# A change to a kernel

A Trainium2 kernel in raw Bass. Each change is traced through the code before it is run; then its result is given, and at the end why.

## The inputs

The reference program's inputs, by name, type and shape:

~~~text
x: float32 [3125, 128]
src: int32 [100000]
dst: int32 [100000]
edge_type_200: int32 [100000]
edge_weight1: float32 [100000, 1]
L0_gnn_V1: float32 [8, 128, 128]
L0_gnn_comp1: float32 [200, 8]
L0_gnn_loop1: float32 [128, 128]
L0_gnn_bias1: float32 [128]
L0_gnn_V2: float32 [8, 128, 128]
L0_gnn_comp2: float32 [200, 8]
L0_gnn_loop2: float32 [128, 128]
L0_gnn_bias2: float32 [128]
L1_gnn_W1: float32 [128, 128]
L1_gnn_b1: float32 [128]
L1_gnn_W2: float32 [128, 128]
L1_gnn_b2: float32 [128]
~~~

## The kernel

This version passes the check below. Parts that the changes do not touch are left out, as marked.

~~~python
from contextlib import ExitStack
import concourse.bass as bass
import numpy as np
from concourse import mybir
ALU = mybir.AluOpType
ACT = mybir.ActivationFunctionType
AX = mybir.AxisListType
F32, F16, BF16, I32 = mybir.dt.float32, mybir.dt.float16, mybir.dt.bfloat16, mybir.dt.int32
P = 128
N, D, E, R, NB = 3125, 128, 100000, 200, 8
GROUPS = -(-N // P)
LAST_ROWS = N - (GROUPS - 1) * P
# ... lines 13 to 57 left out
ET = 8
ET_CHUNKS = TILES // ET
RH = R // 2
# ... lines 61 to 63 left out
def after(eng, sem, value):
    if isinstance(value, int) and value <= 0:
        return
    eng.wait_ge(sem, value)
# ... lines 68 to 72 left out
    def __init__(self, eng, sem, base=0):
        self.eng, self.sem, self.at, self.count = eng, sem, base, 0
# ... lines 75 to 78 left out
def semaphore(nc, t, ctx, name):
    if t.second_branch and t.numbers:
        return ctx.enter_context(nc.semaphore(name, num=t.numbers.pop()))
    made = ctx.enter_context(nc.semaphore(name))
    if t.first_branch:
        t.numbers.append(made.num)
    return made
# ... lines 86 to 91 left out
def prepare(nc, io, t):
    x, src, dst, norm = io["x"], io["src"], io["dst"], io["edge_weight1"]
    with ExitStack() as ctx:
        sb = lambda n, s, d: ctx.enter_context(nc.sbuf_tensor("pre_" + n, s, d))
        sem = lambda n: ctx.enter_context(nc.semaphore("pre_" + n))
# ... lines 97 to 112 left out
        comp = sb("comp", [RH, 2, 2 * NB], F32)
        rest = sb("rest", [RH, 2, 2 * NB], F32)
# ... lines 115 to 118 left out
        pads_set, consts_set = sem("pads_set"), sem("consts_set")
# ... lines 120 to 137 left out
        def _(sp):
# ... lines 139 to 149 left out
            for l, name in enumerate(("L0_gnn_comp1", "L0_gnn_comp2")):
                for h in range(2):
                    sp.dma_start(comp[:, h, l * NB:(l + 1) * NB], io[name][h * RH:(h + 1) * RH, :]).then_inc(comp_in, 16)
# ... lines 153 to 167 left out
        def _(act):
# ... lines 169 to 171 left out
            def relu(c):
                act.wait_ge(scale_ready, c + 1)
                for g in range(c * XG, (c + 1) * XG):
                    ins = nc.scalar.activation(t.H[:, g, :], t.X[:, g, :], ACT.Relu, bias=shift[:, g:g + 1],
                                               scale=rstd[:, g:g + 1])
# ... lines 177 to 191 left out
        def _(pool):
# ... lines 193 to 197 left out
            g.memset(t.ident[:, :], 0.0).then_inc(consts_set, 1)
            g.memset(t.ones[:, :], 1.0).then_inc(consts_set, 1)
            g.memset(t.zero16[:, :], 0.0).then_inc(consts_set, 1)
            g.memset(t.ones16[:, :], 1.0).then_inc(consts_set, 1)
            g.memset(start[:, :], 0.0).then_inc(consts_set, 1)
            g.memset(half_lo[:, :], 0.0).then_inc(consts_set, 1)
            g.memset(wrong[:, :], 0.0).then_inc(consts_set, 1)
            g.memset(edges[:, :, :], 0.0).then_inc(consts_set, 1)
            pool.wait_ge(consts_set, 8)
            g.affine_select(out=t.ident[:, :], in_=t.ident[:, :], compare_op=ALU.not_equal, fill=1.0, base=0,
                            pattern=[[-1, P]], channel_multiplier=1).then_inc(consts_set, 1)
            pool.wait_ge(consts_set, 9)
            g.tensor_copy(t.ident16[:, :], t.ident[:, :]).then_inc(consts_set, 1)
            io_ = lambda out, pattern, base=0, cm=0: g.iota(out, pattern=pattern, base=base, channel_multiplier=cm,
                                                           allow_small_or_imprecise_dtypes=True).then_inc(consts_set, 1)
            io_(t.iota[:, :], [[1, KEYS]])
            io_(t.iota128[:, :], [[1, P]])
# ... lines 215 to 220 stand in the diff
            io_(copy_base[:, :, 1:CPG, 1], [[P, GROUPS], [0, CPG - 1]], base=-MARGIN + P)
            pool.wait_ge(dst_in, 48)
            g.tensor_copy(dst_f[:, :, :], raw_dst[:, :, :]).then_inc(dstf_ready, 1)
            pool.wait_ge(src_in, 48)
            g.tensor_copy(src_f[:, :, :], raw_src[:, :, :]).then_inc(srcf_ready, 1)
            pool.wait_ge(h_out, GROUPS // XG * 16)
            pool.wait_ge(idx_table_ready, 1)
            for i in range(FIRST_TILES):
                if i % CHUNK == 0 and i >= 2 * CHUNK:
                    pool.wait_ge(t.first_in[i // CHUNK % 2], i // CHUNK // 2 * CHUNK * 16)
                g.indirect_dma_start(t.ring[:, i, :], None, t.h1_dram,
                                     bass.IndirectOffsetOnAxis(ap=t.idx[:, i:i + 1], axis=0)).then_inc(t.first_in[i // CHUNK % 2], 16)
        @block.tensor
        def _(pe):
            m = nc.tensor
            def turn(blocks, ps_pair, done):
                for c in range(RAW):
# ... lines 238 to 243 left out
            pe.wait_ge(consts_set, 5)
# ... lines 245 to 252 left out
        def _(dve):
            v = nc.vector
            k = Chain(dve, ve)
            def finish_scale(c):
                cols = slice(c * XG, (c + 1) * XG)
                dve.wait_ge(sd_ready, c + 1)
                k.link(v.reciprocal(rstd[:, cols], rstd[:, cols]))
                v.scalar_tensor_tensor(out=shift[:, cols], in0=mv[:, cols, 0], scalar=-1.0, in1=rstd[:, cols],
                                       op0=ALU.mult, op1=ALU.mult).then_inc(scale_ready, 1)
            for c in range(GROUPS // XG):
                groups = range(c * XG, (c + 1) * XG)
                dve.wait_ge(x_in[c], 32 if c == GROUPS // XG - 1 else 16)
                for g in groups:
                    ins = v.bn_stats(stats[:, g, :], t.X[:, g, :])
                k.link(ins)
                for g in groups:
                    ins = v.bn_aggr(mv[:, g, :], stats[:, g, :])
                k.link(ins)
                v.tensor_scalar(rstd[:, c * XG:(c + 1) * XG], mv[:, c * XG:(c + 1) * XG, 1], EPS, None, ALU.add).then_inc(var_ready, 1)
                if c:
                    finish_scale(c - 1)
            finish_scale(GROUPS // XG - 1)
            dve.wait_ge(src_t, 1)
            v.tensor_copy(t.idx[:, 0:4 * P], ps_src[0][:, :])
# ... lines 277 to 283 stand in the diff
            dve.wait_ge(dst_t, 1)
            last = dst_f[:, RAW - 1, :]
            k.link(v.scalar_tensor_tensor(out=last, in0=last, scalar=float(PAD_DST - 1), in1=last, op0=ALU.is_lt, op1=ALU.mult))
            k.link(v.tensor_reduce(t_max[:, :], dst_f[:, :, :], AX.X, ALU.max))
            v.tensor_tensor(diag[1][:, :, :], t.ident[:, :].unsqueeze(1).to_broadcast(cols),
                            t_max[:, :].unsqueeze(2).to_broadcast(cols), ALU.mult).then_inc(high_ready, 1)
            k.link(v.tensor_single_scalar(ia[:, :], t.idx[:, :], 7, ALU.logical_shift_right))
            v.tensor_copy(fa[:, :], ia[:, :])
            dve.wait_ge(low_done, 1)
            v.tensor_copy(lowest[:, 0:4 * P], ps_low[0][:, :])
            k.link(v.tensor_copy(lowest[:, 4 * P:TILES], ps_low[1][:, 0:TILES - 4 * P]))
            by_chunk = lambda ap: ap.rearrange("p (c i) -> p c i", i=CHUNK)
            k.link(v.tensor_copy(start[:, 1:CHUNKS], by_chunk(lowest[:, :])[:, 1:CHUNKS, 0]))
            spread = lambda ap, parts: ap.unsqueeze(2).to_broadcast([parts, CHUNKS, CHUNK])
            by_half = lambda ap: ap.rearrange("p (h i) -> p h i", i=HALF)
            k.link(v.tensor_copy(half_lo[:, 1:HALVES], by_half(lowest[:, :])[:, 1:HALVES, 0]))
            k.link(v.scalar_tensor_tensor(out=by_half(n0[:, :]), in0=half_lo[:, 0:HALVES].unsqueeze(2).to_broadcast([P, HALVES, HALF]),
                                          scalar=float(HALF_MAX_AT), in1=by_half(lowest[:, :]), op0=ALU.add, op1=ALU.min))
# ... lines 302 to 305 left out
            v.scalar_tensor_tensor(out=t.key[:, :], in0=fa[:, :], scalar=float(TW), in1=t.rel[:, :], op0=ALU.mult, op1=ALU.add)
# ... lines 307 to 321 left out
            for i in reversed(range(HALF)):
                k.link(v.scalar_tensor_tensor(out=words_f[:, :, 0:2], in0=upper, scalar=float(1 << AT_BITS), in1=fours[:, :, :, i], op0=ALU.mult, op1=ALU.add))
                k.link(v.scalar_tensor_tensor(out=words_f[:, :, 2], in0=halves, scalar=float(1 << HALF_BITS), in1=half_at[:, :, i], op0=ALU.mult, op1=ALU.add))
# ... lines 325 to 351 left out
                                   op0=ALU.add, op1=ALU.is_gt)
            v.tensor_tensor(flags(f + 2, CHUNKS - 1), high_c[:, 0:CHUNKS - 1, CHUNK - 2], begin[:, 1:CHUNKS], ALU.is_ge)
            v.scalar_tensor_tensor(out=flags(f + 3, GROUPS - 1), in0=by_group[:, 0:GROUPS - 1, CPG - 1], scalar=float(-NODES),
                                   in1=nodes32[:, 0:GROUPS - 1, CPG - 1], op0=ALU.add, op1=ALU.is_gt)
            side = wrong[:, (f + 3) * CHUNKS + GROUPS:(f + 3) * CHUNKS + 2 * GROUPS]
            v.scalar_tensor_tensor(out=side, in0=by_group[:, :, 1], scalar=float(NODES), in1=nodes32[:, :, 1], op0=ALU.add, op1=ALU.is_lt)
            v.tensor_single_scalar(wrong[:, 2 * TILES + 4 * CHUNKS - 1:2 * TILES + 4 * CHUNKS], begin[:, CHUNKS - 1:CHUNKS],
                                   float(N - CN), ALU.is_lt)
            half_begin, high_h, n0_h = half_lo[0:1, :], by_half(high), by_half(n0_row)
            f += 4
            v.scalar_tensor_tensor(out=wrong[:, f * CHUNKS:f * CHUNKS + HALVES], in0=high_h[:, :, HALF - 1], scalar=float(1 - TW),
                                   in1=n0_h[:, :, HALF - 1], op0=ALU.add, op1=ALU.is_ge)
            v.scalar_tensor_tensor(out=flags(f + 2, HALVES - 1), in0=half_begin[:, 1:HALVES], scalar=float(-HN),
                                   in1=half_begin[:, 0:HALVES - 1], op0=ALU.add, op1=ALU.is_gt)
            v.tensor_tensor(wrong[:, (f + 4) * CHUNKS:(f + 4) * CHUNKS + CHUNKS - 1], high_c[:, 0:CHUNKS - 1, HALF - 2],
                            half_begin.rearrange("p (c h) -> p c h", h=2)[:, 0:CHUNKS - 1, 1], ALU.is_ge)
            k.link(v.tensor_single_scalar(wrong[:, (f + 5) * CHUNKS - 1:(f + 5) * CHUNKS], half_begin[:, HALVES - 1:HALVES],
                                          float(N - HN), ALU.is_lt))
# ... lines 370 to 375 stand in the diff
            k.link(v.tensor_tensor(rest[:, :, :], rest[:, :, :], t.comp[:, :, 1, :], ALU.subtract))
            k.link(v.tensor_copy(t.comp[:, :, 2, :], rest[:, :, :]))
class Coefficients:
    def __init__(self, nc, io, t, ctx, name):
        self.nc, self.io, self.t = nc, io, t
        sem = lambda n: semaphore(nc, t, ctx, f"{name}_{n}")
        self.etype = ctx.enter_context(nc.sbuf_tensor(f"{name}_types", [RH, 2, ET * P], BF16))
        self.onehot = ctx.enter_context(nc.sbuf_tensor(f"{name}_onehot", [RH, 2, 2, ET * P], BF16))
# ... lines 384 to 389 stand in the diff
        count = ET * P if not isinstance(m, int) else min(ET * P, E - m * ET * P)
        rows = self.t.types_dram.rearrange("(a n) -> a n", a=1)
        eng.dma_start(self.etype[:, s % 2, 0:count], rows[:, bass.ds(m * ET * P, count)].to_broadcast([RH, count]))\
           .then_inc(self.etype_in[s], 16)
    def make_onehot(self, eng, m, quarter_m, s):
        after(eng, self.product_done, m - 1)
        eng.wait_ge(self.etype_in[s], (quarter_m + 1) * 16)
        for h in range(2):
# ... lines 398 to 403 stand in the diff
        for e in range(ET):
            for h in range(2):
                ins = self.nc.tensor.matmul(self.ps[:, e * 6 * NB:(e + 1) * 6 * NB], self.onehot[:, s, h, e * P:(e + 1) * P],
                                            flat(self.t.comp[:, h, :, :]), start=(h == 0), stop=(h == 1))
        ins.then_inc(self.product_done, 1)
    def scale(self, eng, m, slot=None):
        eng.wait_ge(self.product_done, m + 1)
        self.nc.vector.tensor_reduce(self.summed[:, :, :], self.ps[:, 0:ET * 6 * NB].rearrange("p (e c n) -> p e n c", c=3, n=2 * NB),
                                     AX.X, ALU.add).then_inc(self.sum_ready, 1)
        eng.wait_ge(self.sum_ready, m + 1)
        for l in range(2):
            into = self.t.coef[l][:, bass.ds(m * ET if l or slot is None else slot * ET, ET), :]
            ins = self.nc.vector.tensor_tensor(into,
                                               self.summed[:, :, :].rearrange("p e (l b) -> p l e b", l=2)[:, l, :, :],
                                               self.t.norm[:, bass.ds(m * ET, ET)].unsqueeze(2).to_broadcast([P, ET, NB]), ALU.mult)
        ins.then_inc(self.coef_ready, 1)
class Finish:
    def __init__(self, nc, t, ctx, name, layer, whole=True):
        self.nc, self.t, self.layer, self.in_chunks = nc, t, layer, not whole
        sb = lambda n, s, d: ctx.enter_context(nc.sbuf_tensor(f"{name}_{n}", s, d))
        sem = lambda n: semaphore(nc, t, ctx, f"{name}_{n}")
# ... lines 425 to 456 left out
    def pe_turn(self, pe, g):
        after(pe, self.hT_ready, g)
        pe.wait_ge(self.staged, g + 1)
        self.nc.tensor.transpose(self.ps_h[:, 0:P], self.h_stage[:, :], self.t.ident[:, :]).then_inc(self.turned, 1)
    def pe_out(self, pe, g, ZT):
        t, m = self.t, self.nc.tensor
        if self.bank(g) is self.ps_o:
            after(pe, self.h_new if self.layer == 0 else self.parts_ready, g)
# ... lines 465 to 485 left out
    def act_relu(self, act, g, rows_dram):
        self.hold(act, self.out_done, g + 1)
        self.nc.scalar.activation(one(self.t.H, g), self.bank(g)[:, 0:P], ACT.Relu).then_inc(self.h_new, 1)
# ... lines 489 to 509 left out
    def dve_x(self, dve, g):
        t, v = self.t, self.nc.vector
        self.k = Chain(dve, self.chain, 8 * g)
        after(dve, self.xs_kept, g)
# ... lines 514 to 521 left out
    def dve_norm(self, dve, g):
# ... lines 523 to 525 left out
        v.tensor_scalar(t.dinv[:, bass.ds(g, 1)], self.roots[:, 1:2], 1.0, None, ALU.mult)
        k.link(v.tensor_scalar(self.r[:, :], self.xs[:, :], self.mv[:, 0:1], self.roots[:, 0:1], ALU.subtract, ALU.mult))
        v.tensor_scalar(self.hn[:, :], self.r[:, :], 0.0, None, ALU.max).then_inc(self.hn_ready, 1)
    def dve_parts(self, dve, g):
        t, v, k = self.t, self.nc.vector, Chain(dve, self.chain, 8 * g + 4)
        after(dve, self.parts_kept, g if self.in_chunks else 2 * g)
        dve.wait_ge(self.w1_done, g + 1)
        k.link(v.tensor_scalar(self.hp[:, :], self.bank(g)[:, P:2 * P], self.roots[:, 1:2], None, ALU.mult))
        split(v, k, self.hp, self.r, self.parts, self.parts_ready)
        assert self.k.count == 4 and k.count == 4
def split(v, k, whole, r, parts, done):
    k.link(v.tensor_scalar(parts[:, 0, :], whole[:, :], 1.0, None, ALU.mult))
    k.link(v.tensor_tensor(r[:, :], whole[:, :], parts[:, 0, :], ALU.subtract))
    k.link(v.tensor_scalar(parts[:, 1, :], r[:, :], 1.0, None, ALU.mult))
    v.tensor_tensor(parts[:, 2, :], r[:, :], parts[:, 1, :], ALU.subtract).then_inc(done, 1)
def relational_layer(nc, io, t, layer, rows_in, rows_out):
    name = f"rel{layer}"
    with ExitStack() as ctx:
        sb = lambda n, s, d: ctx.enter_context(nc.sbuf_tensor(f"{name}_{n}", s, d))
        sem = lambda n: semaphore(nc, t, ctx, f"{name}_{n}")
# ... lines 546 to 560 left out
        if layer == 0:
# ... lines 562 to 568 left out
            co = Coefficients(nc, io, t, ctx, name)
# ... lines 570 to 586 left out
        AHEAD = 6
# ... lines 588 to 606 left out
        def makes(g, j):
            return layer == 0 and not (isinstance(g, int) and g * CPG + j + AHEAD >= ET_CHUNKS)
# ... lines 609 to 635 left out
        def _(pool):
# ... lines 637 to 640 left out
            def half_way(c):
                at = c - LEAD
                if layer == 0:
                    hold(pool, co.product_done, at + (AHEAD + 1) if not (isinstance(c, int) and at + (AHEAD + 1) > ET_CHUNKS) else ET_CHUNKS)
# ... lines 645 to 664 left out
            def ahead_of(c, h):
                if layer == 0:
                    begun = {(5, 0): 1, (5, 1): 3, (6, 0): 5, (6, 1): 6, (7, 0): 7, (7, 1): 8}
                    hold(pool, co.product_done, begun.get((c, h), 0))
# ... lines 669 to 693 left out
        if layer == 0:
            @block.sync
            def _(sp):
                for m in range(AHEAD):
                    co.load(sp, m, m % 4)
                def load_sources(g, j):
                    k, s = number(g + 1, j), j // 2
                    after(sp, pick_ready, 2 * k - 2)
# ... lines 702 to 707 left out
                def group(g, parity):
                    for j in range(chunks_of(g)):
                        if makes(g, j):
                            co.load(sp, g * CPG + (j + AHEAD), (j + AHEAD) % 4)
# ... lines 712 to 720 left out
        else:
            @block.sync
            def _(sp):
                def load_sources(k, s):
                    after(sp, pick_ready, 2 * (k - (SOURCES - 1)))
# ... lines 726 to 748 left out
                        if isinstance(here, int) and 2 * QUADS - 4 < here < UNITS - 1:
                            load_early(here + 1, (here + 1) % 2)
                for k in range(SOURCES - 1):
                    load_sources(k, k)
                sp.wait_ge(roots_kept, 1)
                sp.dma_start(t.root_dram[:, :], roots_t).then_inc(roots_out, 16)
                sp.wait_ge(roots_out, 16)
                groups(sp, group)
                for q in range(2):
                    sp.wait_ge(early_done, UNITS - 1 + q + EARLY_BIAS)
                    s = (UNITS + q) % 2
                    sp.dma_start(t.early_slots[s][:, :, 0:LAST_BLOCKS, :].rearrange("p n b d -> p n (b d)"),
                                 t.A_dram[q * QUAD:(q + 1) * QUAD, :, PASSES * PASS * P:].rearrange("n p d -> p n d")).then_inc(t.last_in[q], 16)
        @block.vector
        def _(dve):
            v = nc.vector
            if layer == 0:
# ... lines 766 to 775 stand in the diff
                                nodes.unsqueeze(1).to_broadcast(shape), ALU.is_equal).then_inc(match_ready, 1)
            def build_lo(c, s):
                after(dve, m_free, c)
                shape = [P, CHUNK, P]
                v.tensor_tensor(lo[s][:, :, :], lows.unsqueeze(1).to_broadcast(shape),
                                t.src_lo[:, bass.ds(c * CHUNK, CHUNK)].unsqueeze(2).to_broadcast(shape), ALU.is_equal)
            def build_keys(c, s):
                shape = [P, CHUNK, KEYS]
                v.tensor_tensor(M[s][:, :, :], keys.unsqueeze(1).to_broadcast(shape),
                                t.key[:, bass.ds(c * CHUNK, CHUNK)].unsqueeze(2).to_broadcast(shape), ALU.is_equal).then_inc(m_ready, 1)
            def weigh(c, s, slot=0):
                after(dve, edges_done, c - 1)
                if layer == 0:
                    dve.wait_ge(co.coef_ready, c + 1)
                dve.wait_ge(match_ready, c + 1)
                shape = [P, CHUNK, NB, TW]
                first = slot * CHUNK if layer == 0 else c * CHUNK
                v.tensor_tensor(C[s][:, :, :, :], match[s].unsqueeze(2).to_broadcast(shape),
                                t.coef[layer][:, bass.ds(first, CHUNK), :].unsqueeze(3).to_broadcast(shape), ALU.mult).then_inc(c_ready, 1)
            def split_rows(k, pieces):
                for g0 in (piece * SPLIT_GROUPS for piece in pieces):
                    part = lambda i: h_parts[:, g0:g0 + SPLIT_GROUPS, i, :]
                    whole = t.H[:, g0:g0 + SPLIT_GROUPS, :]
                    k.link(v.tensor_scalar(part(0), whole, 1.0, None, ALU.mult))
                    k.link(v.tensor_tensor(h_rest, whole, part(0), ALU.subtract))
                    k.link(v.tensor_scalar(part(1), h_rest, 1.0, None, ALU.mult))
                    v.tensor_tensor(part(2), h_rest, part(1), ALU.subtract).then_inc(split_done, 1)
            split_chains = Chain(dve, split_chain)
            def make_pick(c, s, turn, halves=(0, 1)):
                for h in halves:
# ... lines 806 to 808 left out
                    after(dve, picked, 2 * c + (h - 1))
# ... lines 810 to 816 left out
            def keep_early(u):
# ... lines 818 to 821 left out
                if not isinstance(u, int) or u < QUADS:
                    dve.wait_ge(row_in, (u + 1) * 16)
                    v.scalar_tensor_tensor(out=into, in0=root_row[:, 0:cols], scalar=t.bias_col[:, 0:1], in1=ps_early[:, 0:cols],
                                           op0=ALU.mult, op1=ALU.add).then_inc(early_kept, 1)
# ... lines 826 to 828 left out
            def sum_degrees(q, parity):
                dve.wait_ge(a_kept, (q * CPG + (CPG + 1)) * 2 if not is_group(q, GROUPS - 1) else HALVES)
                after(dve, deg_done, q)
                v.tensor_reduce(deg_sum[:, :], A[parity][:, :, MARGIN:MARGIN + P].rearrange("p b n -> p n b"), AX.X, ALU.add).then_inc(deg_summed, 1)
            def fold_degrees(q, parity):
                dve.wait_ge(a_out, (q + 1) * 16)
                after(dve, deg_done, q)
                k = Chain(dve, deg_chain, 4 * q)
                blocks = lambda b0, b1: A[parity][:, b0:b1, MARGIN:MARGIN + P]
                for n in (12, 6, 3):
                    k.link(v.tensor_tensor(blocks(0, n), blocks(0, n), blocks(n, 2 * n), ALU.add))
                k.link(v.tensor_tensor(blocks(0, 2), blocks(0, 2), A[parity][:, 2:SRC_BLOCKS:SRC_BLOCKS - 3, MARGIN:MARGIN + P], ALU.add))
                v.tensor_tensor(deg_sum[:, :], A[parity][:, 0, MARGIN:MARGIN + P], A[parity][:, 1, MARGIN:MARGIN + P], ALU.add).then_inc(deg_summed, 1)
            def keep_deg(q):
                dve.wait_ge(deg_done, q + 1)
                v.tensor_scalar(t.deg[:, bass.ds(q, 1)], fin.ps_h[:, 2 * P:2 * P + 1], 1.0, None, ALU.mult).then_inc(deg_kept, 1)
            if layer == 1:
                dve.sem_inc(early_kept, EARLY_BIAS)
                v.tensor_scalar(roots, t.deg[:, :], 1.0, None, ALU.add).then_inc(plus_ready, 1)
                make_pick(0, 0, 0)
                split_rows(split_chains, range(GROUPS // SPLIT_GROUPS))
                match_nodes(0, 0)
                weigh(0, 0)
                keep_picked(0, 0, CHUNK - 1)
                make_pick(1, 1, 0)
            def group(g, parity):
# ... lines 855 to 862 stand in the diff
                        weigh(c, s, parity * CPG + j)
                        build_keys(c, s)
                        if is_first and j < 3:
                            split_rows(split_chains, ((0, 1), (2, 3), (4,))[j])
                        if j % 2 == 0:
                            behind = (g, 1) if j == 2 else (g - 1, 3)
                            if not (isinstance(g, int) and not first_picks(c - 1)):
                                keep_picked(number(*behind), 0, (parity * CPG + j - 1) % SLOTS_RING * CHUNK + CHUNK - 1)
                            if not (isinstance(g, int) and not first_picks(c + 1)):
                                make_pick(number(g, j + 1), j // 2, g - 1, (1,))
                        else:
                            ahead = (g, 3) if j == 1 else (g + 1, 1)
                            if not (isinstance(g, int) and not first_picks(c + 2)):
                                make_pick(number(*ahead), ahead[1] // 2, ahead[0] - 1, (0,))
                    if layer == 1 and j == 2 and not is_first:
                        fin.dve_x(dve, g - 1)
                    if layer == 1 and j == 3 and not is_first:
                        fin.dve_norm(dve, g - 1)
# ... lines 881 to 890 left out
                    if layer == 0 and not (isinstance(c, int) and c + AHEAD - 1 >= ET_CHUNKS):
                        co.scale(dve, c + (AHEAD - 1), (parity * CPG + j + AHEAD - 1) % COEF_RING)
                    if layer == 0 and j == 2 and not is_first:
                        fold_degrees(g - 1, 1 - parity)
                    if layer == 0 and j == 3 and not is_first:
# ... lines 896 to 920 left out
        def _(pe):
# ... lines 922 to 937 left out
            if layer == 0:
                for m in range(AHEAD):
                    co.multiply(pe, m, m % 2)
# ... lines 941 to 959 left out
            def sum_slab(c, s, at):
                keyed = lambda s, i: M[s][:, i, :].rearrange("p (a w) -> p a w", w=TW)
                half_at = (at[0:HALF], at[PE_ROW:PE_ROW + HALF])
                for h in range(2):
                    into = half_bank(ps_a[h])
                    after(pe, a_kept, 2 * c + (h - 1))
# ... lines 966 to 988 left out
            def next_bank(c, s):
                after(pe, zt_kept, c)
# ... lines 991 to 994 left out
            def degrees(q):
                pe.wait_ge(deg_summed, q + 1)
                after(pe, deg_kept, q)
                pe.wait_ge(fin.h_new, min(q + 2, GROUPS) if isinstance(q, int) and q >= GROUPS - 2 else q + 1)
                m_.matmul(fin.ps_h[:, 2 * P:2 * P + 1], deg_sum[:, :], t.ones[:, 0:1], start=True, stop=True).then_inc(deg_done, 1)
            def turn(g):
                if layer == 0:
                    after(pe, deg_kept, g - 1 if is_group(g, GROUPS - 1) else g)
# ... lines 1003 to 1005 left out
            def pick_rows(c, s):
                after(pe, row_ready, c - 1)
# ... lines 1008 to 1013 left out
            def pick_sixth(c, k, which):
                h = k % 2
                if which == 0:
                    if h == 0:
                        after(pe, row_ready, c)
# ... lines 1019 to 1024 left out
                    ins.then_inc(picked, 1)
            clear(ps_z[0], NB * CN)
            if layer == 1:
                pe.sem_inc(early_done, EARLY_BIAS)
                pe.wait_ge(root_ready, 1)
                m_.transpose(ps_early[0:GROUPS, 0:P], roots, t.ident[:, :]).then_inc(roots_turned, 1)
                pe.wait_ge(roots_kept, 1)
                pe.wait_ge(split_done, GROUPS // SPLIT_GROUPS)
                pick_rows(0, 0)
            def group(g, parity):
                is_first, is_last = is_group(g, 0), is_group(g, GROUPS - 1)
                for j in range(chunks_of(g) if layer == 0 or not is_last else 0):
                    c = g * CPG + j
                    if layer == 1 and is_group(g, GROUPS - 2) and j == 3:
                        for k, r in enumerate(ends):
                            load_words(r, CHUNKS - 2 + k)
                    at = positions(regs[j % 2]) if layer == 0 else None
                    if layer == 0 and j == 1 and not is_first and not is_last:
# ... lines 1043 to 1048 stand in the diff
                        if is_group(g, 1) and j == 0:
                            pe.wait_ge(split_done, GROUPS // SPLIT_GROUPS)
                        pick_sixth(nth, j, 0)
                    if makes(g, j):
                        co.multiply(pe, c + AHEAD, j % 2)
                    if picks_here:
                        pick_sixth(nth, j, 1)
                    if layer == 0 and not (isinstance(c, int) and c == CHUNKS - 1):
                        load_words(regs[1 - j % 2], c + 1)
                    if layer == 1 and not (isinstance(c, int) and c + 1 >= PICKED):
                        pick_rows(c + 1, 1 - j % 2)
                    if layer == 1:
                        load_words(regs[0], c)
# ... lines 1062 to 1069 stand in the diff
                        if layer == 1 and i == CHUNK - 1 and not (isinstance(c, int) and c >= PICKED):
                            pe.wait_ge(row_ready, c + 1)
                        if picks_here and i == HALF:
                            pick_sixth(nth, j, 2)
                        if layer == 0 and i == CHUNK - 1 and j % 2 == 1 and not (isinstance(c, int) and not first_picks(c)):
                            pe.wait_ge(row_ready, number(g, j) + 1)
                        ins = m_.matmul(bank(ps_z[s], NB)[:, :, bass.ds(at[i], TW)], ring[:, first + i, :], C[s][:, i, :, :],
                                        start=False, stop=(i == n - 1))
                    ins.then_inc(z_done, 1)
                    if not (isinstance(c, int) and c == CHUNKS - 1):
                        next_bank(c, s)
                        m_.matmul(bank(ps_z[1 - s], NB)[:, :, 0:1], ring[:, first + CHUNK - 1, :], C[s][:, CHUNK - 1, :, bass.ds(at[CHUNK], 1)],
                                  start=False, stop=False).then_inc(edges_done, 1)
                    if layer == 1 and j == 1 and not is_first and not is_last:
                        out(g - 1, 1 - parity)
                    if unit_of(g, j) is not None:
                        early(unit_of(g, j), unit_of(g, j) % 2 if isinstance(g, int) else parity)
                    if layer == 1 and j == 3 and not is_first:
# ... lines 1088 to 1093 left out
            if layer == 0:
                out(GROUPS - 1, (GROUPS - 1) % 2)
                degrees(GROUPS - 2)
                degrees(GROUPS - 1)
# ... lines 1098 to 1137 left out
        def _(act):
# ... lines 1139 to 1144 left out
                    copies.append((1 - parity, at[1]))
                if j == CPG - 1 and not is_group(g, GROUPS - 1):
                    copies.append((1 - parity, at[1]))
                return copies
            def spread_slab(g, j, parity, at, h):
                hold(act, a_kept, (g * CPG + j) * 2 + h)
                hold(act, a_done, (g * CPG + j) * 2 + (h + 1))
                if j == CPG - 1 and h == 0:
                    hold(act, deg_done, g)
                    hold(act, a_out, g * 16)
                for into, column in places(g, j, parity, at):
                    ins = s_.activation(A[into][:, :, bass.ds(column, HN)], half_bank(ps_a[h]), ACT.Copy)
                ins.then_inc(a_kept, 1)
            def spread(g, j, parity, at, s):
                hold(act, zt_kept, g * CPG + j)
                hold(act, z_done, g * CPG + (j + 1))
                if j == CPG - 1:
                    hold(act, fin.out_done, g)
# ... lines 1163 to 1168 stand in the diff
                act.wait_ge(roots_turned, 1)
                s_.activation(roots_t, ps_early[0:GROUPS, 0:P], ACT.Copy).then_inc(roots_kept, 1)
            def finish(q, rows):
                if layer == 0:
                    if is_group(q, 0):
                        hold(act, split_done, GROUPS // SPLIT_GROUPS)
                    fin.act_relu(act, q, rows_out)
                else:
                    fin.act_x(act, q)
            def group(g, parity):
                is_first, is_last = is_group(g, 0), is_group(g, GROUPS - 1)
                for j in range(chunks_of(g)):
                    c, s = g * CPG + j, j % 2
                    act.load(regs, t.copy_at[0:1, bass.ds(c, 1), :].rearrange("p a b -> p (a b)"))
                    if layer == 0:
                        act.load(half_regs, t.half_copy_at[0:1, bass.ds(c, 1), :].rearrange("p a b -> p (a b)"))
                    at = [act.snap(r, min_val=0, max_val=MARGIN + P) for r in regs + half_regs]
                    if layer == 0:
                        spread_slab(g, j, parity, at[2:4], 0)
# ... lines 1188 to 1193 stand in the diff
                    if j == 0 and is_first:
                        fin.act_stage(act, 0)
                    if j == layer + 1 and not is_first and not is_last:
                        finish(g - 1, rows_out)
                    if j == 2 and not is_first:
                        fin.act_stage(act, g)
                    if j == 3:
                        fin.act_hT(act, g)
                    if is_last and j == 0:
                        fin.act_stage(act, g)
                        if layer == 1:
                            fin.act_parts(act, g - 2)
                        finish(g - 1, rows_out)
                        fin.act_hT(act, g)
                    if is_last and j == 1 and layer == 1:
                        fin.act_hnT(act, g - 1)
                        fin.act_parts(act, g - 1)
# ... lines 1211 to 1217 left out
def dense_hidden(nc, t):
    name = "gcn0"
    with ExitStack() as ctx:
        sem = lambda n: semaphore(nc, t, ctx, f"{name}_{n}")
# ... lines 1222 to 1224 left out
        scale = ctx.enter_context(nc.sbuf_tensor(f"{name}_scale", [P, GROUPS], F32))
# ... lines 1226 to 1241 left out
        def _(pe):
            m = nc.tensor
            def sum_blocks(q):
                n, b0 = quad_slabs(q), PASSES * PASS
                pe.wait_ge(t.last_in[q], 16)
                after(pe, sum_ready, q - 1)
# ... lines 1248 to 1257 left out
            def weigh(q):
                pe.wait_ge(hidden_ready, q + 1)
                after(pe, hp_ready, q - 1)
# ... lines 1261 to 1279 left out
        def _(act):
            s_ = nc.scalar
            for q in range(QUADS + 1):
                if q < QUADS:
                    act.wait_ge(sum_ready, q + 1)
                    after(act, w_done, q - 1)
                    s_.activation(hidden[q % 2][:, 0:cols(q)], summed[q % 2][:, 0:cols(q)], ACT.Relu).then_inc(hidden_ready, 1)
# ... lines 1287 to 1292 left out
        def _(dve):
            v = nc.vector
            v.tensor_tensor(scale[:, :], t.dinv[:, :], t.dinv[:, :], ALU.mult).then_inc(scale_ready, 1)
            dve.wait_ge(scale_ready, 1)
            def add(q):
                dve.wait_ge(t_done, q + 1)
                after(dve, hidden_ready, q - 1)
# ... lines 1300 to 1304 left out
            def scaled(q):
                dve.wait_ge(w_done, q + 1)
                v.tensor_tensor(t.HP[1][:, own(q), :], by_slab(ps_o[q % 2], q),
                                scale[:, own(q)].unsqueeze(2).to_broadcast([P, quad_slabs(q), P]), ALU.mult).then_inc(hp_ready, 1)
            def remainder(q):
                after(dve, third_ready, q - 1)
# ... lines 1311 to 1320 left out
def dense_last(nc, t, out):
    name = "gcn1"
    with ExitStack() as ctx:
        sb = lambda n, s, d: ctx.enter_context(nc.sbuf_tensor(f"{name}_{n}", s, d))
        sem = lambda n: semaphore(nc, t, ctx, f"{name}_{n}")
# ... lines 1326 to 1340 left out
        def _(sp):
            def load(g, s, m):
                if isinstance(m, int) and m == 0:
                    return
                after(sp, agg_done, g - (SLOTS - 1))
# ... lines 1346 to 1348 left out
        def _(pe):
            def group(g, s, m):
                pe.wait_ge(t.a_in[s], (m + 1) * 16)
                after(pe, tail.z_ready, g - (SLOTS - 1))
# ... lines 1353 to 1364 left out
        def _(dve):
            v = nc.vector
            def group(g, s, m):
                dve.wait_ge(agg_done, g + 1)
                after(dve, z_out[s], m * 16)
# ... lines 1370 to 1373 left out
class DenseTail:
    def __init__(self, nc, t, ctx, name, last):
        self.nc, self.t, self.last = nc, t, last
        sem = lambda n: semaphore(nc, t, ctx, f"{name}_{n}")
        self.z_ready, self.passed = sem("z_ready"), sem("waits_passed")
        self.layer = 1 if last else 0
# ... lines 1380 to 1388 left out
    def scale_add(self, v, g, z, rest):
        return v.scalar_tensor_tensor(out=z[:, :], in0=z[:, :], scalar=self.t.dinv[:, bass.ds(g, 1)], in1=rest,
                                      op0=ALU.mult, op1=ALU.add)
# ... lines 1392 to 1394 left out
        ins = self.scale_add(v, g, z, t.bias_all[self.layer][:, :])
# ... lines 1396 to 1400 left out
    def pe_turn(self, pe, g, z):
        if isinstance(g, int) and g < 0:
            return
        after(pe, self.zT_ready, g)
# ... lines 1405 to 1415 left out
    def act(self, act, g, slot):
# ... lines 1417 to 1419 left out
        if exists(g - 2):
            hold(self.w_done, g - 1)
            s.activation(one(t.HP[1], g - 2), self.ps_o[:, 0:P], ACT.Copy, scale=t.dinv[:, bass.ds(g - 2, 1)]).then_inc(self.hp_kept, 1)
        if exists(g - 1):
            hold(self.w_done, g - 1)
            hold(self.turned, g)
            s.activation(self.zT[:, :], self.ps_t[:, 0:P], ACT.Relu).then_inc(self.zT_ready, 1)
# ... lines 1427 to 1430 left out
    def pe_multiply(self, pe, g):
# ... lines 1432 to 1434 left out
        after(pe, self.hp_kept, g)
        self.nc.tensor.matmul(self.ps_o[:, 0:P], self.zT[:, :], self.t.W[3][:, :], start=True, stop=True).then_inc(self.w_done, 1)
    def split_begin(self, dve, g, s):
        after(dve, self.parts_kept, g - (SLOTS - 1) + PARTS_BIAS)
        dve.wait_ge(self.hp_kept, g + 1)
        dve.sem_inc(self.passed, 1)
        self.nc.vector.tensor_scalar(self.parts[s][:, 0, :], one(self.t.HP[1], g), 1.0, None, ALU.mult).then_inc(self.chain, 1)
# ... lines 1442 to 1445 left out
    def split_second(self, dve, g, s):
        dve.wait_ge(self.chain, 3 * g + 2)
        self.nc.vector.tensor_scalar(self.parts[s][:, 1, :], self.r[:, :], 1.0, None, ALU.mult).then_inc(self.chain, 1)
# ... lines 1449 to 1451 left out
def any_order_coefficients(nc, io, t):
    with ExitStack() as ctx:
        co = Coefficients(nc, io, t, ctx, "any_coef")
# ... lines 1455 to 1464 left out
        def _(sp):
            chunks(sp, lambda m, quarter_m, s: co.load(sp, m, s))
        @block.tensor
        def _(pe):
            chunks(pe, lambda m, quarter_m, s: co.multiply(pe, m, s % 2))
        @block.vector
        def _(dve):
            def step(m, quarter_m, s):
                co.make_onehot(dve, m, quarter_m, s)
                co.scale(dve, m)
# ... lines 1475 to 1478 left out
        sb = lambda n, s, d: ctx.enter_context(nc.sbuf_tensor(f"{name}_{n}", s, d))
        sem = lambda n: semaphore(nc, t, ctx, f"{name}_{n}")
# ... lines 1481 to 1507 left out
def any_order_relational(nc, t, layer, rows_in, rows_out):
    name = f"any_rel{layer}"
    with ExitStack() as ctx:
# ... lines 1511 to 1557 left out
        def _(dve):
# ... lines 1559 to 1562 left out
            with dve.Fori(0, GROUPS) as g:
# ... lines 1564 to 1566 left out
                with dve.Fori(0, TILES) as tile:
# ... lines 1568 to 1570 left out
                    v.tensor_tensor(C[:, :, :], way.match[:, :].unsqueeze(1).to_broadcast(shape),
                                    t.coef[layer][:, bass.ds(tile, 1), :].rearrange("p a b -> p (a b)").unsqueeze(2).to_broadcast(shape),
                                    ALU.mult).then_inc(way.factor_ready, 1)
# ... lines 1574 to 1587 left out
def any_order_gcn(nc, t, layer, rows_in, rows_out, out):
    name = f"any_gcn{layer}"
    last = layer == 1
    with ExitStack() as ctx:
# ... lines 1592 to 1620 left out
        def _(act):
            def group(g):
                if last:
                    tail.store(act, g, z, out, stored)
                else:
                    tail.hold(act, tail.turned, g + 1)
                    nc.scalar.activation(tail.zT[:, :], tail.ps_t[:, 0:P], ACT.Relu).then_inc(tail.zT_ready, 1)
# ... lines 1628 to 1634 left out
        def _(dve):
            v = nc.vector
            def group(g):
# ... lines 1638 to 1649 left out
                else:
                    dve.wait_ge(tail.w_done, g + 1)
                    v.tensor_scalar(tail.hp[:, :], tail.ps_o[:, 0:P], t.dinv[:, bass.ds(g, 1)], None, ALU.mult)\
# ... lines 1653 to 1655 left out
class Tensors:
    pass
def program(nc, io, out, force_slow=False):
    t = Tensors()
    t.numbers, t.first_branch, t.second_branch = [], False, False
    with ExitStack() as ctx:
        sb = lambda n, s, d: ctx.enter_context(nc.sbuf_tensor(n, s, d))
        dram = lambda n, s, d: nc.dram_tensor(n, s, d, kind="Internal").ap()
        t.h1_dram, t.h2_dram = dram("h1_rows", (GROUPS * P, D), F32), dram("h2_rows", (GROUPS * P, D), F32)
        t.types_dram = dram("edge_types", (E,), BF16)
        t.A_dram = dram("A_slabs", (GROUPS, P, SRC_BLOCKS * P), F16)
        t.X, t.H = sb("X", [P, GROUPS, D], F32), sb("H", [P, GROUPS, D], F32)
        t.V = [sb(f"V{i}", [P, NB, D], F32) for i in range(2)]
        t.W = [sb(f"W{i}", [P, D], F32) for i in range(4)]
        t.bias_row = [sb(f"bias_row{i}", [1, D], F32) for i in range(2)]
        t.bias_all = [sb(f"bias_all{i}", [P, D], F32) for i in range(2)]
        t.ident, t.ones, t.ones16 = sb("ident", [P, P], F32), sb("ones", [P, P], F32), sb("ones16", [P, 2], F16)
        t.idx = sb("idx_table", [P, TILES], I32)
# ... lines 1674 to 1679 stand in the diff
        t.type_id = sb("type_id", [P, 2], F32)
        t.pe_row, t.copy_at = sb("pe_row", [1, CHUNKS, WORDS], I32), sb("copy_at", [1, CHUNKS + 2, 2], I32)
        t.slow = sb("slow", [1, 1], I32)
        t.deg, t.dinv = sb("deg", [P, GROUPS], F32), sb("dinv", [P, GROUPS], F32)
        t.ring = sb("ring", [P, RING, D], F32)
        t.first_in = [ctx.enter_context(nc.semaphore(n)) for n in ("ring_even", "ring_odd")]
        t.ident16, t.bias_col = sb("ident16", [P, P], BF16), sb("bias_col", [P, 1], F32)
        t.root_dram = dram("degree_roots", (GROUPS, P), F32)
        first_only = ExitStack()
        t.src_lo = first_only.enter_context(nc.sbuf_tensor("src_lo_table", [P, TILES], BF16, side="right"))
        t.key = first_only.enter_context(nc.sbuf_tensor("key_table", [P, TILES], BF16, side="right"))
        t.half_copy_at = first_only.enter_context(nc.sbuf_tensor("half_copy_at", [1, CHUNKS + 2, 4], I32, side="right"))
        prepare(nc, io, t)
        slow = nc.values_load(t.slow[0:1, 0:1], min_val=0, max_val=1)
        hp_rows = [dram(f"hp_rows{i}", (GROUPS * P, D), F32) for i in range(2)]
        right = lambda c, n, s, d: c.enter_context(nc.sbuf_tensor(n, s, d, side="right"))
        left = lambda c, n, s, d: c.enter_context(nc.sbuf_tensor(n, s, d))
        t.HP, t.S = [None, None], [None, None]
# ... lines 1698 to 1734 left out
def kernel(**inputs):
# ... lines 1736 to 1741 left out
    for name in _INS:
        a = _np.ascontiguousarray(inputs[name])
        arrays[f"in_{name}_dram"] = a
        io[name] = nc.dram_tensor(f"in_{name}_dram", a.shape, _mybir.dt.from_np(a.dtype), kind="ExternalInput").ap()
# ... lines 1746 to 1749 left out
~~~

## The check

Each version is built for the chip and then run in the instruction-level simulator with its race detector on. The run must end, and the outputs must be finite and agree with the reference within bounds. A version can fail by a data race, a semaphore race, a deadlock, NaN or inf, wrong values, a read of memory that it has not written, or a refusal by the build. The simulator fills memory that was never written with NaN and refuses most reads of bytes that still belong to an earlier tile.

## Change 1, to the kernel above

~~~diff
--- before.py
+++ after.py
@@ -215,6 +215,7 @@
             io_(t.node_id[:, :], [[P, SRC_BLOCKS]], cm=1)
             io_(t.type_id[:, :], [[RH, 2]], cm=1)
             io_(t.group_lo[:, :], [[P, GROUPS]])
+            g.memset(t.one_col[:, :], 1.0).then_inc(consts_set, 1)
             io_(nodes32[:, :, :], [[P, GROUPS], [NODES, CPG]])
             io_(copy_base[:, :, :, 0], [[P, GROUPS], [0, CPG]], base=-MARGIN)
             io_(copy_base[:, :, 0, 1], [[P, GROUPS]], base=-MARGIN - P)
@@ -277,7 +278,7 @@
             v.tensor_copy(t.idx[:, 4 * P:TILES], ps_src[1][:, 0:TILES - 4 * P]).then_inc(idx_table_ready, 1)
             dve.wait_ge(dstf_ready, 1)
             k.link(v.tensor_reduce(t_min[:, :], dst_f[:, :, :], AX.X, ALU.min))
-            dve.wait_ge(consts_set, 19)
+            dve.wait_ge(consts_set, 20)
             cols = [P, RAW, P]
             v.tensor_tensor(diag[0][:, :, :], t.ident[:, :].unsqueeze(1).to_broadcast(cols),
                             t_min[:, :].unsqueeze(2).to_broadcast(cols), ALU.mult).then_inc(low_ready, 1)
@@ -370,6 +371,7 @@
             k.link(v.tensor_reduce(bad[:, :], wrong[:, :], AX.X, ALU.add))
             k.link(v.tensor_scalar(t.slow[:, :], bad[0:1, 0:1], 0.0, None, ALU.is_gt))
             dve.wait_ge(comp_in, 64)
+            v.tensor_scalar(t.less_type[:, :], t.type_id[0:RH, :], -1.0, None, ALU.mult)
             k.link(v.tensor_copy(t.comp[:, :, 0, :], comp[:, :, :]))
             k.link(v.tensor_tensor(rest[:, :, :], comp[:, :, :], t.comp[:, :, 0, :], ALU.subtract))
             k.link(v.tensor_copy(t.comp[:, :, 1, :], rest[:, :, :]))
@@ -384,6 +386,7 @@
         self.ps = ctx.enter_context(nc.psum_tensor(f"{name}_ps", [P, 512], F32))
         self.etype_in = [sem(f"types_in{s}") for s in range(4)]
         self.summed, self.sum_ready = ctx.enter_context(nc.sbuf_tensor(f"{name}_summed", [P, ET, 2 * NB], F32)), sem("sum_ready")
+        self.squared = sem("squared")
         self.onehot_ready, self.product_done, self.coef_ready = sem("onehot_ready"), sem("product_done"), sem("coef_ready")
     def load(self, eng, m, s):
         after(eng, self.onehot_ready, m - 1)
@@ -398,6 +401,16 @@
             ins = self.nc.vector.tensor_scalar(self.onehot[:, s % 2, h, :], self.etype[:, s % 2, :], self.t.type_id[0:RH, h:h + 1],
                                                None, ALU.is_equal)
         ins.then_inc(self.onehot_ready, 1)
+    def square_and_turn(self, act, m, quarter_m, s, h):
+        if h == 0:
+            after(act, self.product_done, m - 1)
+            act.wait_ge(self.etype_in[s], (quarter_m + 1) * 16)
+        ins = self.onehot[:, s % 2, h, :]
+        self.nc.scalar.activation(ins, self.etype[:, s % 2, :], ACT.Square, bias=self.t.less_type[:, h:h + 1]).then_inc(self.squared, 1)
+        act.wait_ge(self.squared, 2 * m + (h + 1))
+        made = self.nc.scalar.activation(ins, ins, ACT.Relu, bias=self.t.one_col[:, 0:1], scale=-1.0)
+        if h == 1:
+            made.then_inc(self.onehot_ready, 1)
     def multiply(self, eng, m, s):
         after(eng, self.coef_ready, m)
         eng.wait_ge(self.onehot_ready, m + 1)
@@ -766,10 +779,8 @@
                 v.tensor_copy(node_ids, t.node_id[:, :]).then_inc(consts_ready, 1)
                 v.tensor_copy(keys, t.iota[:, :]).then_inc(consts_ready, 1)
                 dve.wait_ge(consts_ready, 2)
-                for m in range(AHEAD):
-                    co.make_onehot(dve, m, m // 4, m % 4)
-                    if m:
-                        co.scale(dve, m - 1, m - 1)
+                for m in range(AHEAD - 1):
+                    co.scale(dve, m, m)
             def match_nodes(c, s):
                 shape = [P, CHUNK, TW]
                 v.tensor_tensor(match[s], t.rel[:, bass.ds(c * CHUNK, CHUNK)].unsqueeze(2).to_broadcast(shape),
@@ -855,8 +866,6 @@
                 is_first, is_last = is_group(g, 0), is_group(g, GROUPS - 1)
                 for j in range(chunks_of(g) if layer == 0 or not is_last else 0):
                     c, s = g * CPG + j, j % 2
-                    if makes(g, j):
-                        co.make_onehot(dve, c + AHEAD, g + (j + AHEAD) // 4, (j + AHEAD) % 4)
                     if layer == 0:
                         match_nodes(c, s)
                         build_lo(c, s)
@@ -1043,6 +1052,8 @@
                         out(g - 1, 1 - parity)
                     if layer == 0:
                         sum_slab(c, j % 2, at)
+                    if layer == 0 and j == 3 and not is_first:
+                        degrees(g - 1)
                     picks_here = layer == 0 and not (isinstance(g, int) and not first_picks(c if j % 2 else c + 1))
                     nth = number(g, j // 2 * 2 + 1)
                     if picks_here:
@@ -1062,8 +1073,6 @@
                         at = positions(regs[0])
                     if layer == 1 and j == 0 and not (isinstance(g, int) and g < 2):
                         fin.pe_w1(pe, g - 2)
-                    if layer == 0 and j == 3 and not is_first:
-                        degrees(g - 1)
                     s, n = sum_edges(g, c, j, at)
                     first = (parity * CPG + j) * CHUNK
                     for i in range(n):
@@ -1163,6 +1172,9 @@
                 for into, column in places(g, j, parity, at):
                     ins = s_.activation(ZT[into][:, :, bass.ds(column, CN)], bank(ps_z[s], NB), ACT.Copy)
                 ins.then_inc(zt_kept, 1)
+            for m in range(AHEAD if layer == 0 else 0):
+                for h in range(2):
+                    co.square_and_turn(act, m, m // 4, m % 4, h)
             if layer == 1:
                 act.wait_ge(plus_ready, 1)
                 s_.activation(roots, roots, ACT.Sqrt).then_inc(root_ready, 1)
@@ -1188,6 +1200,8 @@
                         spread_slab(g, j, parity, at[4:6], 1)
                     if layer == 1 and j == 0 and not (isinstance(g, int) and g < 2):
                         fin.act_hnT(act, g - 2)
+                    for h in range(2 if makes(g, j) else 0):
+                        co.square_and_turn(act, c + AHEAD, g + (j + AHEAD) // 4, (j + AHEAD) % 4, h)
                     spread(g, j, parity, at, s)
                     if layer == 1 and j == 0 and not (isinstance(g, int) and (g < 2 or is_last)):
                         fin.act_parts(act, g - 2)
@@ -1674,6 +1688,7 @@
         t.dst, t.norm = sb("dst_table", [P, TILES], F32), sb("norm_table", [P, TILES], F32)
         t.rel = sb("rel_table", [P, TILES], F32)
         t.comp = sb("comp_parts", [RH, 2, 3, 2 * NB], BF16)
+        t.less_type, t.one_col = sb("less_type", [RH, 2], F32), sb("one_col", [RH, 1], F32)
         t.group_lo = sb("group_lo", [P, GROUPS], F32)
         t.iota, t.iota128, t.zero16 = sb("iota", [P, KEYS], F32), sb("iota128", [P, P], F16), sb("zero16", [P, 512], BF16)
         t.node_id = sb("node_id", [P, SRC_BLOCKS], F32)
~~~

### Trace

1. Hunks in order.
- 215: GpSimd memset of the new `t.one_col` to 1.0, one more increment of `consts_set`.
- 278: the VectorE wait on `consts_set` goes from 19 to 20.
- 371: VectorE writes the new `t.less_type` = -`t.type_id[0:RH, :]`, with no increment.
- 386: new semaphore `squared` in `Coefficients`.
- 401: new `square_and_turn`: ScalarE reads `etype`, writes `onehot[:, s % 2, h, :]` twice; uses `product_done`, `etype_in[s]`, `squared`, `onehot_ready`.
- 779: the VectorE prologue loses `make_onehot`; `scale` runs for m = 0..4.
- 866: `make_onehot` leaves the VectorE group loop.
- 1052, 1073: `degrees(g - 1)` moves up on TensorE, to just after `sum_slab`.
- 1172, 1200: ScalarE calls `square_and_turn` in the prologue and before `spread`.
- 1688: SBUF tensors `less_type` [100, 2] and `one_col` [100, 1], fp32.

2. Does `consts_set` still count right? Before: 8 memsets, `affine_select` (9), the `ident16` copy (10), then iotas `iota`, `iota128`, `node_id`, `type_id`, `group_lo`, `nodes32` and three `copy_base` (19). That agrees with the old 19. The memset makes 20, again the full total. The waits for 8, 9 and TensorE's 5 concern increments that precede the insertion. `pe.wait_ge(consts_set, 5)` falls among the first eight memsets and is untouched. Any wait on `consts_set` in left-out lines is not visible.

3. Who writes the new names? `less_type` reads `type_id` on VectorE after the wait for 20, which includes that iota. It is written in full, [100, 2]. `one_col` is written in full by the memset. Both are first read in `relational_layer`, a later block. VectorE carries `t.comp` over the same boundary with only `k.link`; the block ending itself is left out. On VectorE the neighbours are `dve.wait_ge(comp_in, 64)` and the copy into `t.comp`, which touch neither new tensor. Twelve bytes per partition are added.

4. Values. With t the edge type and id the partition's type, both integers below 200, exact in bf16: Square gives (t - id)², Relu gives max(0, 1 - (t - id)²). Equal types give 0 then 1. A difference of 1 gives 1 then 0. Larger squares round in bf16 but stay above 1, at most 199² = 39601, finite. The result equals `is_equal`. The Trainium skill, "ScalarE: Activation LUTs", states out = func(scale·in + bias) with per-partition pointer bias, and gives square and relu a 1 ULP budget. Operands: SBUF, 100 partitions from 0, 1024 elements, bias [100, 1] fp32. All legal.

5. The `squared` chain. m = 0: h = 0 waits 1, h = 1 waits 2. m = 1 waits 3, 4. In the loop m = c + 6 continues at 13, 14. Each wait asks for every increment issued so far, so the Square is complete before the Relu reads it. At the wait for 2m + 1, the previous increment 2m was already waited for on ScalarE. The count holds as long as m runs without gaps, and `makes` only cuts the tail where c + 6 ≥ ET_CHUNKS.

6. `onehot_ready` rides only on the h = 1 Relu. Is the h = 0 Relu covered? It precedes the h = 1 Square on the same queue, and ScalarE waited for that Square to complete. The Trainium skill, "PSUM — Partial Sum Buffer", calls the ScalarE queue strict FIFO, and the increment fires on completion of the last instruction of the four. The h = 0 Relu writes a different half from anything the h = 1 pair touches. `multiply` waits `onehot_ready` ≥ m + 1, one increment per m as before.

7. Slot reuse. `onehot` slot s % 2 = m % 2 was last read by `multiply(m - 2)`; `after(act, self.product_done, m - 1)` covers it (m = 2 waits 1; m = 0, 1 skip). The previous ScalarE write, Relu(m - 2), is ordered through `onehot_ready` and `product_done`. `etype` slot: `load(m)` waits `onehot_ready` ≥ m - 1, the Relu of m - 2, which follows both Squares by the `squared` waits. `etype_in[s]` arguments are copied unchanged: m = 4 waits 32 on s = 0, m = 6 (g = 0, j = 0) waits 32 on s = 2. A short last `count` leaves stale types from two chunks before, written bytes.

8. Waits removed from VectorE: `product_done` ≥ m - 1 and `etype_in`. VectorE no longer touches `etype` or `onehot` here. `scale` keeps its own `product_done` ≥ m + 1. Do consecutive `scale` calls now collide in `summed`? The reduce of m + 1 overwrites what the two `tensor_tensor` of m read. It waits `product_done` ≥ m + 2, and `multiply(m + 1)` waits `coef_ready` ≥ m + 1, the last instruction of `scale(m)`. The same wait guards the PSUM bank `ps`. The old prologue also scaled 0..4. With the earlier wait gone, `weigh(c)` still runs on `edges_done`, `coef_ready`, `match_ready`.

9. Prologue cycle? ScalarE m = 2 needs multiply(0), which needs onehot(0). multiply(1) needs scale(0), which needs multiply(0). load(2) needs onehot(0). The chain advances to multiply(5), needing scale(4). TensorE lines before 938 are left out.

10. Loop cycle, chunk c. ScalarE: `spread_slab` h = 0, 1, then onehot(c + 6), then `spread` waiting `z_done` ≥ c + 1. onehot(c + 6) needs multiply(c + 4), issued at TensorE chunk c - 2. TensorE chunk c: `sum_slab`, multiply(c + 6) needing onehot(c + 6) and `coef_ready` ≥ c + 6, then the edges. That `coef_ready` value is scale(c + 5), issued in VectorE chunk c after `weigh` and `build_keys`; it needs multiply(c + 5) from chunk c - 1. load(c + 6) needs onehot(c + 4). All point backwards.

11. The case j = 3. `spread_slab` h = 0 holds for `deg_done` ≥ g, produced by `degrees(g - 1)`. In the old position that matmul came after multiply(c + 6), which now waits on ScalarE behind that hold: a cycle. The move places `degrees` before `multiply` and removes it. Can `degrees(g - 1)` itself be met there? `deg_summed` ≥ g comes from `fold_degrees(g - 1)` in VectorE j = 2, needing `a_out` and `deg_done` ≥ g - 1. `h_new` ≥ g comes from `finish(g - 1)` at ScalarE j = 1. `deg_kept` ≥ g - 1 is from the group before. `sum_slab(c)` ahead of it waits `a_kept` ≥ 2c - 1 and 2c, both from chunk c - 1. For g = 1, c = 7: 13 and 14, spread at c = 6. None of these printed waits depends on chunk c.

12. Does the earlier `degrees` collide in `fin.ps_h`? It crossed only `pick_sixth`, `multiply` and `load_words`. If those waits gave implicit order against `act_hT` or `turn`, that is decided in left-out lines (425 to 456, 1003 to 1005, 1088 to 1093). The printed `after(pe, deg_kept, q)` and the `h_new` wait travel with it. `act_hT(g - 1)` at j = 3 precedes `act_relu(g - 1)` on ScalarE, so the `h_new` wait orders that read of the bank first.

13. Forecast. No fault follows from the printed lines. The riskiest new access is the ScalarE write of `onehot` against TensorE's read, closed by `after(act, self.product_done, m - 1)` and the `onehot_ready` wait. Second is the moved `degrees`, closed by its `h_new` wait. Unseen waits in the dynamic loop leave some doubt. The version is expected to pass.

Verdict before the run: it passes the check (chance of passing: 77 in 100).

### Result

The version passed the check. It also gave the right result on a Trainium2 chip.

## Why change 1 passed

A near version deadlocked:

~~~text
DeadlockException: Deadlock detected!
simulate(): machine quiescent with 43 timeline(s) still parked — deadlock:
  core 0 I-1105: parked on SemWait { wait: SyncWait { sync_type: semaphore, id: 176, ant_name: Some("rel0_onehot_ready"), wait_mode: sem_ge_imm, wait_value: Some(14), wait_reg: None }, receive_overhead_ns: 0 }
  core 0 I-1524: parked on SemWait { wait: SyncWait { sync_type: semaphore, id: 165, ant_name: Some("rel0_deg_done"), wait_mode: sem_ge_imm, wait_value: Some(1), wait_reg: None }, receive_overhead_ns: 7 }
[cut]
~~~

From that version to this one:

~~~diff
--- before.py
+++ after.py
@@ -1053,4 +1053,6 @@
                     if layer == 0:
                         sum_slab(c, j % 2, at)
+                    if layer == 0 and j == 3 and not is_first:
+                        degrees(g - 1)
                     picks_here = layer == 0 and not (isinstance(g, int) and not first_picks(c if j % 2 else c + 1))
                     nth = number(g, j // 2 * 2 + 1)
@@ -1072,6 +1074,4 @@
                     if layer == 1 and j == 0 and not (isinstance(g, int) and g < 2):
                         fin.pe_w1(pe, g - 2)
-                    if layer == 0 and j == 3 and not is_first:
-                        degrees(g - 1)
                     s, n = sum_edges(g, c, j, at)
                     first = (parity * CPG + j) * CHUNK
~~~

The weak place is chunk `j == 3`. The change puts the producer of `onehot_ready` on ScalarE, after `spread_slab`, which at `j == CPG - 1 and h == 0` runs `hold(act, deg_done, g)`. `deg_done` comes from `degrees(g - 1)` on TensorE.

In the near version `degrees(g - 1)` stood after `co.multiply(pe, c + AHEAD, j % 2)`, which waits for `onehot_ready` ≥ m + 1. I-1105 is parked on `rel0_onehot_ready` 14, the value `multiply` waits for at m = 13: c = 7, g = 1, j = 3, taking CPG as 4 (not printed). The message names no engine, and `load` at m = 15 waits for the same value. I-1524 is parked on `rel0_deg_done` 1, likely that ScalarE hold with g = 1; `keep_deg(0)` waits for the same value. TensorE waits for ScalarE's Relu, and ScalarE waits for a matmul queued behind TensorE's wait.

The rule comes from the code: a wait blocks what follows it in that engine's stream, so where meeting that wait depends on another engine, the increment which that engine needs to get there must be issued before it. Both hunks move `degrees(g - 1)` ahead of `multiply`; its printed waits on `deg_summed`, `deg_kept` and `fin.h_new` are met by earlier chunks.

The original kernel had the late position safely because `make_onehot` ran on VectorE, not behind ScalarE's hold. The near version on a chip: not run.

The trace in hindsight. The forecast was right. Step 11 decided it: it found the cycle through `deg_done` and `multiply(c + 6)`, at g = 1, c = 7, which matches the values 14 and 1 in the message.

Steps 3, 9 and 12 rested on left-out lines: the block ending, TensorE's prologue, and what `act_hT` reads in `fin.ps_h`. Step 11 took CPG as 4 without a printed line, and the call of `keep_deg` that it relies on is not printed either. The pass settles these for the checker, along with the unseen `consts_set` and loop waits; the chip run gave right values. Step 13 ranked the `onehot` write above the moved `degrees` and named the `h_new` wait, though the position before `multiply` is what the near version lacked.

To carry over. When a change moves the producer of a semaphore to another engine, list every wait that stands ahead of it in that engine's stream, including those of one loop position such as `j == CPG - 1`. Check that each is met by an instruction issued before the consumer's own wait.
